# A change to a kernel

A Trainium2 kernel in Tile for eight cores. Each change is traced through the code before it is run; then its result is given, and at the end why.

## The inputs

From the reference program:

~~~python
kernel_name = 'mk_flamingo_gated_d1_seqx_r8_8afc83'
~~~

The reference program's inputs, by name, type and shape, before any split over the cores:

~~~text
x: bfloat16 [32, 56, 128]
ctx_1024: bfloat16 [32, 1500, 128]
g_xattn: bfloat16 [1]
g_ffn: bfloat16 [1]
L0_xattn_Wq: bfloat16 [128, 128]
L0_xattn_bq: bfloat16 [128]
L0_xattn_Wk: bfloat16 [128, 128]
L0_xattn_bk: bfloat16 [128]
L0_xattn_Wv: bfloat16 [128, 128]
L0_xattn_bv: bfloat16 [128]
L0_xattn_Wo: bfloat16 [128, 128]
L0_xattn_bo: bfloat16 [128]
L0_ffn_router_w: bfloat16 [160, 128]
L0_ffn_expert_bias: bfloat16 [160]
L0_ffn_w_gate: bfloat16 [160, 64, 128]
L0_ffn_w_down: bfloat16 [160, 128, 64]
L0_ffn_w_gate_shared: bfloat16 [64, 128]
L0_ffn_w_down_shared: bfloat16 [128, 64]
~~~

## The kernel

This version passes the check below.

~~~python
import numpy as np
import ml_dtypes
import concourse.tile as tile
from concourse import mybir, bass
BF = mybir.dt.bfloat16
F32 = mybir.dt.float32
AF = mybir.ActivationFunctionType
ALU = mybir.AluOpType
NB, T, C, D, H = 4, 56, 1500, 128, 16
KC, CW = 12, 125
HT = 112
NE, NI = 160, 64
NJ = 80
def input_shard_spec():
    c = ("core_a", "core_b", "hbm")
    return {"x": (c, None, None), "ctx_1024": (c, None, None)}
def _consts():
    cb = np.zeros((128, 128 + 2 * T), np.float32)
    cb[:, :128] = np.eye(128)
    for s in range(2):
        for r in range(128):
            if s == 0 or r >= 32:
                cb[r, 128 + s * T + (s * 96 + r) % T] = 1.0
    cf = np.zeros((128, 4 + 64), np.float32)
    for p in range(128):
        cf[p, (p % 32) // 8] = 1.0 / np.sqrt(8.0)
        for s in range(2):
            h = (s * 96 + p) // T
            cf[p, 4 + s * 32 + h * 8:4 + s * 32 + h * 8 + 8] = 1.0
    return cb.astype(ml_dtypes.bfloat16), cf
def kernel(tc, ins, outs):
    nc = tc.nc
    cbn, cfn = _consts()
    cb_d = nc.inline_tensor(cbn, name="cst_bf")
    cf_d = nc.inline_tensor(cfn, name="cst_f32")
    with tc.sbuf_pool(name="sb", bufs=1) as sb, \
            tc.sbuf_pool(name="wk", bufs=2) as wk, \
            tc.tile_pool(name="dr", bufs=1, space=bass.MemoryType.DRAM) as dr, \
            tc.psum_pool(name="ps", bufs=3) as ps, \
            tc.psum_pool(name="ps1", bufs=1) as ps1:
        cst = sb.tile([128, 128 + 2 * T], BF, name="cst")
        cstf = sb.tile([128, 68], F32, name="cstf")
        ident = cst[:, 0:128]
        xs = sb.tile([HT, 2, D], BF, name="xs")
        wkn = sb.tile([128, 128], BF, name="wkn")
        wqT = sb.tile([128, 128], BF, name="wqT")
        wvT = sb.tile([128, 128], BF, name="wvT")
        woT = sb.tile([128, 128], BF, name="woT")
        ctxT = sb.tile([128, NB * C + 16], BF, name="ctxT")
        bqc = sb.tile([128, 1], BF, name="bqc")
        bvc = sb.tile([128, 1], BF, name="bvc")
        mhalf = sb.tile([128, 1], F32, name="mhalf")
        nc.vector.memset(mhalf[:], -0.5)
        warm = sb.tile([128, 1], F32, name="warm")
        nc.scalar.activation(warm[:], mhalf[:], AF.Exp)
        nc.scalar.dma_start(out=xs[:], in_=ins["x"].rearrange("b t d -> (b t) d").rearrange("(h p) d -> p h d", p=HT))
        nc.gpsimd.dma_start(out=cst[:], in_=cb_d[:, :])
        nc.sync.dma_start_transpose(out=wqT[:], in_=ins["L0_xattn_Wq"][:, :])
        cf = ins["ctx_1024"].rearrange("b c d -> (b c) d")
        nc.sync.dma_start_transpose(out=ctxT[:, 0:752], in_=cf[0:752, :])
        nc.scalar.dma_start(out=wkn[:], in_=ins["L0_xattn_Wk"][:, :])
        nc.gpsimd.dma_start(out=cstf[:], in_=cf_d[:, :])
        nc.gpsimd.dma_start(out=bqc[:], in_=ins["L0_xattn_bq"].rearrange("(p o) -> p o", o=1))
        nc.sync.dma_start_transpose(out=wvT[:], in_=ins["L0_xattn_Wv"][:, :])
        for a, b in ((752, 1504), (1504, 3008), (3008, 4512), (4512, 6000)):
            nc.sync.dma_start_transpose(out=ctxT[:, a:b], in_=cf[a:b, :])
        nc.sync.dma_start_transpose(out=woT[:], in_=ins["L0_xattn_Wo"][:, :])
        rwT = sb.tile([128, NE], BF, name="rwT")
        wgsT = sb.tile([128, NI], BF, name="wgsT")
        wdsn = sb.tile([128, NI], BF, name="wdsn")
        wdsT = sb.tile([NI, 128], BF, name="wdsT")
        wgT = sb.tile([128, NE * NI], BF, name="wgT")
        wdn = sb.tile([128, NE, NI], BF, name="wdn")
        wdT = sb.tile([128, NJ, 128], BF, name="wdT")
        nc.sync.dma_start_transpose(out=rwT[:], in_=ins["L0_ffn_router_w"][:, :])
        nc.sync.dma_start_transpose(out=wgsT[:], in_=ins["L0_ffn_w_gate_shared"][:, :])
        nc.sync.dma_start(out=wdsn[:], in_=ins["L0_ffn_w_down_shared"][:, :])
        wg = ins["L0_ffn_w_gate"].rearrange("e i h -> (e i) h")
        wd = ins["L0_ffn_w_down"].rearrange("e h i -> h e i")
        for j in range(4):
            nc.sync.dma_start_transpose(out=wgT[:, j * 2560:(j + 1) * 2560], in_=wg[j * 2560:(j + 1) * 2560, :])
        for j in range(4):
            nc.sync.dma_start(out=wdn[:, j * 40:(j + 1) * 40, :], in_=wd[:, j * 40:(j + 1) * 40, :])
        for j in range(4):
            nc.sync.dma_start_transpose(out=wdT[:, j * 20:(j + 1) * 20, :],
                                        in_=wdn[:, j * 40:(j + 1) * 40, :].rearrange("h e i -> h (e i)"))
        V = sb.tile([CW, NB * KC, 4, 33], BF, name="V")
        tg = sb.tile([128, 2], F32, name="tg")
        def layernorm(src, dst):
            st = wk.tile([HT, 6], F32, name="st")
            mv = wk.tile([HT, 2], F32, name="mv")
            rs = wk.tile([HT, 1], F32, name="rs")
            nc.vector.bn_stats(out=st[:], in_=src)
            nc.vector.bn_aggr(out=mv[:], in_=st[:])
            nc.vector.tensor_scalar(rs[:], mv[:, 1:2], 1e-5, None, ALU.add)
            nc.gpsimd.tensor_tensor(rs[:], rs[:], mhalf[0:HT, :], ALU.pow)
            nc.vector.tensor_scalar(dst, src, mv[:, 0:1], rs[:], ALU.subtract, ALU.mult)
        xn1 = sb.tile([HT, 2, D], BF, name="xn1")
        xnT1 = sb.tile([128, 2, HT], BF, name="xnT1")
        qm = sb.tile([128, NB, 4 * T], BF, name="qm")
        def make_qt(h):
            layernorm(xs[:, h, :], xn1[:, h, :])
            p = ps1.tile([128, HT], BF, name="mt", tag="m")
            nc.tensor.transpose(p[:], xn1[:, h, :], ident[0:HT, 0:HT])
            nc.vector.tensor_copy(xnT1[:, h, :], p[:])
            pq = ps1.tile([128, HT], F32, name="pq", tag="m")
            nc.tensor.matmul(pq[:], lhsT=wqT[:], rhs=xnT1[:, h, :], start=True, stop=True)
            for i in range(2):
                nc.vector.scalar_tensor_tensor(
                    qm[:, 2 * h + i, :].rearrange("p (j t) -> p j t", j=4),
                    pq[:, i * T:(i + 1) * T].unsqueeze(1).to_broadcast([128, 4, T]), bqc[:],
                    cstf[:, 0:4].unsqueeze(2).to_broadcast([128, 4, T]), ALU.add, ALU.mult)
        make_qt(0)
        nc.gpsimd.dma_start(out=bvc[:], in_=ins["L0_xattn_bv"].rearrange("(p o) -> p o", o=1))
        rows = sb.tile([1, 128 + NE], BF, name="rows")
        nc.gpsimd.dma_start(out=rows[:, 0:128], in_=ins["L0_xattn_bo"].rearrange("(o p) -> o p", o=1))
        nc.gpsimd.dma_start(out=rows[:, 128:128 + NE], in_=ins["L0_ffn_expert_bias"].rearrange("(o p) -> o p", o=1))
        gg = sb.tile([128, 2], BF, name="gg")
        nc.gpsimd.dma_start(out=gg[:, 0:1], in_=ins["g_xattn"][:].partition_broadcast(128))
        nc.gpsimd.dma_start(out=gg[:, 1:2], in_=ins["g_ffn"][:].partition_broadcast(128))
        nc.gpsimd.memset(V[:, :, :, 32:33], 1.0)
        ones = sb.tile([1, 128], BF, name="ones")
        nc.gpsimd.memset(ones[:], 1.0)
        nc.gpsimd.memset(ctxT[:, NB * C:], 0.0)
        nc.scalar.activation(tg[:], gg[:], AF.Tanh)
        QT = sb.tile([128, NB, H * T], BF, name="QT")
        def make_q(b):
            pp = [ps.tile([128, 2, 512], F32, name="S", tag="S") for _ in range(2)]
            for g in range(4):
                r = slice(32 * g, 32 * g + 32)
                nc.tensor.matmul(pp[g // 2][:, g % 2, 0:224], lhsT=wkn[r, :], rhs=qm[r, b, :], start=True, stop=True)
            for i in range(2):
                dst = QT[:, b, i * 448:(i + 1) * 448].rearrange("p (a c) -> p a c", a=2)
                if b == 0 and i == 1:
                    nc.scalar.copy(dst, pp[i][:, :, 0:224])
                else:
                    nc.vector.tensor_copy(dst, pp[i][:, :, 0:224])
        def make_v(b, g):
            p = ps1.tile([128, 4, 128], F32, name="pv", tag="m")
            for i in range(4):
                c0 = b * C + (g * 4 + i) * CW
                nc.tensor.matmul(p[:, i, :], lhsT=ctxT[:, c0:c0 + 128], rhs=wvT[:], start=(i == 0), stop=True,
                                 skip_group_check=True)
            k0 = b * KC + g * 4
            nc.vector.tensor_copy(V[:, k0:k0 + 4, :, 0:32],
                                  p[0:CW, :, :].rearrange("p k (g j) -> p k g j", g=4))
        Ss, Es, Os = {}, {}, {}
        def score(b, k):
            p = ps.tile([128, 2, 512], F32, name="S", tag="S")
            c0 = b * C + k * CW
            for a in range(2):
                nc.tensor.matmul(p[:, a, 0:448], lhsT=ctxT[:, c0:c0 + 128], rhs=QT[:, b, a * 448:(a + 1) * 448],
                                 start=True, stop=True)
            Ss[b, k] = p
        def expo(b, k):
            e = wk.tile([128, H * T], BF, name="E", bufs=3)
            p = Ss.pop((b, k))
            nc.scalar.activation(e[0:CW, :].rearrange("p (a c) -> p a c", a=2), p[0:CW, :, 0:448], AF.Exp)
            Es[b, k] = e
        def av(b, k):
            if k == 0:
                Os[b] = ps1.tile([128, 8, 33], F32, name="O", tag="O")
            o, e = Os[b], Es.pop((b, k))
            for g in range(4):
                for s in range(2):
                    c0 = g * 224 + s * 96
                    nc.tensor.matmul(o[:, g * 2 + s, :], lhsT=e[0:CW, c0:c0 + 128], rhs=V[:, b * KC + k, g, :],
                                     start=(k == 0 and g == 0 and s == 0), stop=(k == KC - 1), skip_group_check=True)
        aT = sb.tile([128, 2, HT], BF, name="aT")
        den = sb.tile([128, NB, 8], F32, name="den")
        def finish(b):
            o = Os.pop(b)
            om = wk.tile([128, 2, 4, 32], BF, name="om")
            tmp = wk.tile([128, 4, 2, 32], F32, name="tmp")
            rec = wk.tile([128, 8], F32, name="rec")
            nc.vector.tensor_copy(den[:, b, :], o[:, :, 32])
            nc.vector.reciprocal(rec[:], den[:, b, :])
            o4 = o[:].rearrange("p (g s) j -> p g s j", s=2)
            msk = cstf[:, 4:68].rearrange("p (s j) -> p s j", s=2).unsqueeze(1).to_broadcast([128, 4, 2, 32])
            nc.vector.tensor_tensor(tmp[:], o4[:, :, :, 0:32], msk, ALU.mult)
            nc.vector.tensor_tensor(om[:].rearrange("p s g j -> p g s j"), tmp[:],
                                    rec[:].rearrange("p (g s) -> p g s", s=2).unsqueeze(3).to_broadcast([128, 4, 2, 32]),
                                    ALU.mult)
            pa = ps1.tile([128, T], F32, name="pa", tag="m")
            for s in range(2):
                nc.tensor.matmul(pa[:], lhsT=om[:, s, :, :].rearrange("p g j -> p (g j)"),
                                 rhs=cst[:, 128 + s * T:128 + (s + 1) * T], start=(s == 0), stop=(s == 1))
            nc.vector.tensor_scalar(aT[:, b // 2, (b % 2) * T:(b % 2 + 1) * T], pa[:], bvc[:], None, ALU.add)
        x2 = sb.tile([HT, 2, D], F32, name="x2")
        xT2 = sb.tile([128, 2, 2, HT], BF, name="xT2")
        cbt = sb.tile([128, 2, NJ, HT], BF, name="cbt")
        def boundary(h):
            py = ps1.tile([HT, 128], F32, name="py", tag="m")
            nc.tensor.matmul(py[:], lhsT=aT[:, h, :], rhs=woT[:], start=True, stop=False)
            nc.tensor.matmul(py[:], lhsT=ones[:, 0:HT], rhs=rows[:, 0:128], start=False, stop=True)
            nc.vector.scalar_tensor_tensor(x2[:, h, :], py[:], tg[0:HT, 0:1], xs[:, h, :], ALU.mult, ALU.add)
            xn = wk.tile([HT, D], F32, name="xn")
            hl = wk.tile([HT, 2, D], BF, name="hl")
            layernorm(x2[:, h, :], xn[:])
            nc.vector.tensor_copy(hl[:, 0, :], xn[:])
            nc.vector.tensor_tensor(hl[:, 1, :], xn[:], hl[:, 0, :], ALU.subtract)
            pt = ps1.tile([128, 2, HT], BF, name="pt", tag="m")
            for i in range(2):
                nc.tensor.transpose(pt[:, i, :], hl[:, i, :], ident[0:HT, 0:HT])
            nc.vector.tensor_copy(xT2[:, h, :, :], pt[:])
            pr = ps1.tile([HT, NE], F32, name="pr", tag="m")
            nc.tensor.matmul(pr[:], lhsT=xT2[:, h, 0, :], rhs=rwT[:], start=True, stop=False)
            nc.tensor.matmul(pr[:], lhsT=xT2[:, h, 1, :], rhs=rwT[:], start=False, stop=False)
            nc.tensor.matmul(pr[:], lhsT=ones[:, 0:HT], rhs=rows[:, 128:128 + NE], start=False, stop=True)
            pb = wk.tile([HT, NE], F32, name="pb")
            nc.scalar.activation(pb[:], pr[:], AF.Tanh, scale=0.5)
            nc.vector.tensor_scalar(pb[:], pb[:], 1.0, 0.5, ALU.add, ALU.mult)
            m8 = wk.tile([HT, 8], F32, name="m8")
            nc.vector.max(out=m8[:], in_=pb[:])
            rest = wk.tile([HT, NE], F32, name="rest")
            nc.vector.match_replace(out=rest[:], in_to_replace=m8[:], in_values=pb[:], imm_value=0.0)
            sm = wk.tile([HT, 1], F32, name="sm")
            nc.vector.reduce_sum(out=sm[:], in_=m8[:], axis=mybir.AxisListType.X)
            nc.vector.tensor_scalar(sm[:], sm[:], 1e-9, None, ALU.add)
            rw = wk.tile([HT, 1], F32, name="rw")
            nc.vector.reciprocal(rw[:], sm[:])
            nc.vector.tensor_tensor(rest[:], pb[:], rest[:], ALU.subtract)
            cm = wk.tile([HT, NE], BF, name="cm")
            nc.vector.tensor_scalar(cm[:], rest[:], rw[:], 2.5, ALU.mult, ALU.mult)
            pc = ps1.tile([128, 2, HT], BF, name="pc", tag="m")
            nc.tensor.transpose(pc[:, 0, :], cm[:, 0:128], ident[0:HT, 0:HT])
            nc.tensor.transpose(pc[0:32, 1, :], cm[:, 128:160], ident[0:HT, 0:HT])
            ct = wk.tile([128, 2, HT], BF, name="ct")
            nc.vector.tensor_copy(ct[:, 0, :], pc[:, 0, :])
            nc.vector.tensor_copy(ct[0:32, 1, :], pc[0:32, 1, :])
            cd = dr.tile([2, NJ, HT], BF, name=f"cd{h}")
            cde = cd[:].rearrange("a j t -> j a t")
            nc.gpsimd.dma_start(out=cde[0:64], in_=ct[:, 0, :])
            nc.gpsimd.dma_start(out=cde[64:80], in_=ct[0:32, 1, :])
            for q in range(2):
                for e in range(2):
                    last = nc.gpsimd.dma_start(out=cbt[64 * e:64 * e + 64, h, q * 40:(q + 1) * 40, :],
                                  in_=cd[:][e, q * 40:(q + 1) * 40, :].partition_broadcast(64))
            return last
        h1 = sb.tile([128, 2, NJ * HT + 16], BF, name="h1")
        hs = sb.tile([NI, 2, 128], BF, name="hs")
        nc.gpsimd.memset(h1[:, :, NJ * HT:], 0.0)
        nc.gpsimd.memset(hs[:, :, HT:], 0.0)
        xo = sb.tile([HT, 2, D], BF, name="xo")
        def gate(h, u):
            p = ps.tile([128, 2, 512], F32, name="S", tag="S")
            for i in range(8):
                j = u * 8 + i
                nc.tensor.matmul(p[:, i // 4, (i % 4) * HT:(i % 4 + 1) * HT], lhsT=wgT[:, j * 128:(j + 1) * 128],
                                 rhs=xT2[:, h, 0, :], start=(i % 4 == 0), stop=True, skip_group_check=True)
            nc.scalar.activation(h1[:, h, u * 896:(u + 1) * 896].rearrange("p (a c) -> p a c", a=2),
                                 p[:, :, 0:448], AF.Silu)
            nc.vector.tensor_tensor(h1[:, h, u * 896:(u + 1) * 896], h1[:, h, u * 896:(u + 1) * 896],
                                    cbt[:, h, u * 8:(u + 1) * 8, :].rearrange("p j t -> p (j t)"), ALU.mult)
        def gate_shared(h):
            p = ps1.tile([NI, HT], F32, name="psh", tag="m")
            nc.tensor.matmul(p[:], lhsT=wgsT[:], rhs=xT2[:, h, 0, :], start=True, stop=True)
            nc.scalar.activation(hs[:, h, 0:HT], p[:], AF.Silu)
        Ys = {}
        def down(h, u):
            if u == 0:
                Ys[h] = ps1.tile([128, 128], F32, name="Y", tag="O")
                nc.tensor.matmul(Ys[h][:], lhsT=hs[:, h, :], rhs=wdsT[:], start=True, stop=False)
            for i in range(8):
                j = u * 8 + i
                nc.tensor.matmul(Ys[h][:], lhsT=h1[:, h, j * HT:j * HT + 128], rhs=wdT[:, j, :],
                                 start=False, stop=(j == NJ - 1))
        def final(h):
            nc.vector.scalar_tensor_tensor(xo[:, h, :], Ys[h][0:HT, :], tg[0:HT, 1:2], x2[:, h, :], ALU.mult, ALU.add)
        make_v(0, 0)
        make_q(0)
        units = [(b, k) for b in range(NB) for k in range(KC)]
        score(*units[0])
        score(*units[1])
        for i, (b, k) in enumerate(units):
            expo(b, k)
            if i + 2 < len(units):
                score(*units[i + 2])
            if b == 0 and k == 2:
                make_qt(1)
            if b == 0 and k in (1, 4):
                make_v(0, 1 + k // 4)
            if b + 1 < NB:
                if k in (5, 7, 9):
                    make_v(b + 1, (k - 5) // 2)
                if k == 8:
                    make_q(b + 1)
            av(b, k)
            if k == KC - 1:
                finish(b)
                if b == 0:
                    pw = ps1.tile([NI, 128], BF, name="pw", tag="m")
                    nc.tensor.transpose(pw[:], wdsn[:], ident)
                    nc.vector.tensor_copy(wdsT[:], pw[:])
                if b % 2 == 1:
                    last = boundary(b // 2)
        every = sb.tile([HT, 2, 8, D], BF, name="every")
        ov = outs[0].rearrange("b t d -> (b t) d").rearrange("(r h p) d -> h p r d", r=8, h=2)
        def exchange(h):
            with tc.collective(replica_groups=[list(range(8))], shared_outs=[every[:, h]], sems=1) as cc:
                (recv,) = cc.sems
                cc.remote_dma_broadcast_einops(every[:, h], xo[:, h, :], remote_sem=recv, repeat="R p f -> S p R f")
                cc.wait_inc(recv, 16, acquire=[every[:, h]])
            nc.sync.dma_start(out=ov[h], in_=every[:, h])
        tc.hold_ready_signals([list(range(8))], last.ins)
        for h in range(2):
            gate_shared(h)
            for u in range(10):
                gate(h, u)
                if u > 1:
                    down(h, u - 2)
            down(h, 8)
            down(h, 9)
            final(h)
            exchange(h)
~~~

## The check

Each version is built for the chip and then run in the instruction-level simulator with its race detector on. The run must end, and the outputs must be finite and agree with the reference within bounds. A version can fail by a data race, a semaphore race, a deadlock, NaN or inf, wrong values, a read of memory that it has not written, or a refusal by the build. The simulator fills memory that was never written with NaN and refuses most reads of bytes that still belong to an earlier tile. Tile gives a tile its slot at its first write; tiles of one tag take their slots in the order in which the code first writes them, while other ready work may be reordered; a deadlock over slots is found when the kernel is built.

## Change 1, to the kernel above

~~~diff
--- before.py
+++ after.py
@@ -42,7 +42,8 @@
         cstf = sb.tile([128, 68], F32, name="cstf")
         ident = cst[:, 0:128]
         xs = sb.tile([HT, 2, D], BF, name="xs")
-        wkn = sb.tile([128, 128], BF, name="wkn")
+        wkT = sb.tile([128, 128], BF, name="wkT")
+        kT = sb.tile([128, NB * C + 16], BF, name="kT")
         wqT = sb.tile([128, 128], BF, name="wqT")
         wvT = sb.tile([128, 128], BF, name="wvT")
         woT = sb.tile([128, 128], BF, name="woT")
@@ -55,14 +56,14 @@
         nc.scalar.activation(warm[:], mhalf[:], AF.Exp)
         nc.scalar.dma_start(out=xs[:], in_=ins["x"].rearrange("b t d -> (b t) d").rearrange("(h p) d -> p h d", p=HT))
         nc.gpsimd.dma_start(out=cst[:], in_=cb_d[:, :])
+        cf = ins["ctx_1024"].rearrange("b c d -> (b c) d")
+        nc.sync.dma_start_transpose(out=ctxT[:, 0:512], in_=cf[0:512, :])
+        nc.sync.dma_start_transpose(out=wkT[:], in_=ins["L0_xattn_Wk"][:, :])
         nc.sync.dma_start_transpose(out=wqT[:], in_=ins["L0_xattn_Wq"][:, :])
-        cf = ins["ctx_1024"].rearrange("b c d -> (b c) d")
-        nc.sync.dma_start_transpose(out=ctxT[:, 0:752], in_=cf[0:752, :])
-        nc.scalar.dma_start(out=wkn[:], in_=ins["L0_xattn_Wk"][:, :])
         nc.gpsimd.dma_start(out=cstf[:], in_=cf_d[:, :])
         nc.gpsimd.dma_start(out=bqc[:], in_=ins["L0_xattn_bq"].rearrange("(p o) -> p o", o=1))
         nc.sync.dma_start_transpose(out=wvT[:], in_=ins["L0_xattn_Wv"][:, :])
-        for a, b in ((752, 1504), (1504, 3008), (3008, 4512), (4512, 6000)):
+        for a, b in ((512, 1504), (1504, 3008), (3008, 4512), (4512, 6000)):
             nc.sync.dma_start_transpose(out=ctxT[:, a:b], in_=cf[a:b, :])
         nc.sync.dma_start_transpose(out=woT[:], in_=ins["L0_xattn_Wo"][:, :])
         rwT = sb.tile([128, NE], BF, name="rwT")
@@ -122,19 +123,16 @@
         ones = sb.tile([1, 128], BF, name="ones")
         nc.gpsimd.memset(ones[:], 1.0)
         nc.gpsimd.memset(ctxT[:, NB * C:], 0.0)
-        nc.scalar.activation(tg[:], gg[:], AF.Tanh)
-        QT = sb.tile([128, NB, H * T], BF, name="QT")
-        def make_q(b):
-            pp = [ps.tile([128, 2, 512], F32, name="S", tag="S") for _ in range(2)]
-            for g in range(4):
-                r = slice(32 * g, 32 * g + 32)
-                nc.tensor.matmul(pp[g // 2][:, g % 2, 0:224], lhsT=wkn[r, :], rhs=qm[r, b, :], start=True, stop=True)
-            for i in range(2):
-                dst = QT[:, b, i * 448:(i + 1) * 448].rearrange("p (a c) -> p a c", a=2)
-                if b == 0 and i == 1:
-                    nc.scalar.copy(dst, pp[i][:, :, 0:224])
-                else:
-                    nc.vector.tensor_copy(dst, pp[i][:, :, 0:224])
+        nc.gpsimd.memset(kT[:, NB * C:], 0.0)
+        def make_k(b, g):
+            p = ps1.tile([128, 500], F32, name="pk", tag="m")
+            c0 = b * C + g * 500
+            nc.tensor.matmul(p[:], lhsT=wkT[:], rhs=ctxT[:, c0:c0 + 500], start=True, stop=True)
+            if b == 0 and g == 0:
+                nc.scalar.copy(kT[:, c0:c0 + 256], p[:, 0:256])
+                nc.vector.tensor_copy(kT[:, c0 + 256:c0 + 500], p[:, 256:500])
+            else:
+                nc.vector.tensor_copy(kT[:, c0:c0 + 500], p[:])
         def make_v(b, g):
             p = ps1.tile([128, 4, 128], F32, name="pv", tag="m")
             for i in range(4):
@@ -146,12 +144,17 @@
                                   p[0:CW, :, :].rearrange("p k (g j) -> p k g j", g=4))
         Ss, Es, Os = {}, {}, {}
         def score(b, k):
-            p = ps.tile([128, 2, 512], F32, name="S", tag="S")
-            c0 = b * C + k * CW
-            for a in range(2):
-                nc.tensor.matmul(p[:, a, 0:448], lhsT=ctxT[:, c0:c0 + 128], rhs=QT[:, b, a * 448:(a + 1) * 448],
-                                 start=True, stop=True)
-            Ss[b, k] = p
+            pp = [ps.tile([128, 2, 512], F32, name="S", tag="S") for _ in range(2)]
+            for r in range(2):
+                for i in range(2):
+                    for a in range(2):
+                        g = 2 * a + (r + i) % 2
+                        c0 = b * C + (k + i) * CW
+                        rows = slice(32 * g, 32 * g + 32)
+                        nc.tensor.matmul(pp[i][:, a, (g % 2) * 224:(g % 2 + 1) * 224], lhsT=kT[rows, c0:c0 + 128],
+                                         rhs=qm[rows, b, :], start=(r == 0), stop=True, skip_group_check=True)
+            for i in range(2):
+                Ss[b, k + i] = pp[i]
         def expo(b, k):
             e = wk.tile([128, H * T], BF, name="E", bufs=3)
             p = Ss.pop((b, k))
@@ -267,26 +270,30 @@
                                  start=False, stop=(j == NJ - 1))
         def final(h):
             nc.vector.scalar_tensor_tensor(xo[:, h, :], Ys[h][0:HT, :], tg[0:HT, 1:2], x2[:, h, :], ALU.mult, ALU.add)
+        make_k(0, 0)
+        pairs = [(b, k) for b in range(NB) for k in range(0, KC, 2)]
+        score(*pairs[0])
         make_v(0, 0)
-        make_q(0)
-        units = [(b, k) for b in range(NB) for k in range(KC)]
-        score(*units[0])
-        score(*units[1])
-        for i, (b, k) in enumerate(units):
+        for i, (b, k) in enumerate(pairs):
             expo(b, k)
-            if i + 2 < len(units):
-                score(*units[i + 2])
+            expo(b, k + 1)
+            if b == 0 and k in (0, 4):
+                make_k(0, 1 + k // 4)
+            if i + 1 < len(pairs):
+                score(*pairs[i + 1])
+            av(b, k)
+            av(b, k + 1)
             if b == 0 and k == 2:
                 make_qt(1)
-            if b == 0 and k in (1, 4):
+                nc.scalar.activation(tg[:], gg[:], AF.Tanh)
+            if b == 0 and k in (0, 4):
                 make_v(0, 1 + k // 4)
             if b + 1 < NB:
-                if k in (5, 7, 9):
-                    make_v(b + 1, (k - 5) // 2)
-                if k == 8:
-                    make_q(b + 1)
-            av(b, k)
-            if k == KC - 1:
+                if k in (2, 4, 6):
+                    make_k(b + 1, (k - 2) // 2)
+                if k in (6, 8, 10):
+                    make_v(b + 1, (k - 6) // 2)
+            if k == KC - 2:
                 finish(b)
                 if b == 0:
                     pw = ps1.tile([NI, 128], BF, name="pw", tag="m")
~~~

### Trace

1. The hunks, in order.
 - Tiles: `wkn` goes; `wkT` [128,128] and `kT` [128, 6016] BF arrive.
 - Loads: ctxT is transposed in pieces 0:512, 512:1504 and onward. `wkT` is a DMA transpose on sync, and the scalar load of `wkn` goes.
 - `QT` and `make_q` go; a memset of the `kT` tail and `make_k` (tag m, 500 fp32 columns) come. The Tanh of `gg` moves.
 - `score` now writes two tag-S tiles with eight 32-row matmuls.
 - The main loop runs over 24 pairs, with make_k, make_v, make_qt and finish re-timed.

2. Loads. `ctxT[:, 0:512]` followed by `(512, 1504)` leaves no gap, and the row counts 512 and 992 are multiples of 16. All transposes stay on sync, so there is one transpose stream. `make_k(0, 0)` reads 0:500, inside the first piece. `make_v(0, 0)` reads up to 375+128 = 503, also inside it. `make_k(0, 1)` reads 500:1000 across two pieces, and Tile tracks both writers.

3. Is the algebra kept? Before, `lhsT=wkn[r, :]` gave the sum over o in a group of Wk[o,c]·q[o], which was then multiplied by the context. Now `lhsT=wkT[:]`, with wkT holding Wk transposed, gives kT[o,c]. The score then contracts `kT[rows, ...]` with `qm[rows, b, :]` over the same 32 rows. With `g = 2 * a + (r + i) % 2`, the column is a·448 + (g%2)·224 = g·224, which is what `av` reads at `g * 224 + s * 96`. The head mask in `qm` is unchanged. The bf16 rounding moves from QT to kT, at similar size.

4. Does each 128-column window of `kT` have its bytes?
 - score(0,0) reads 0:128 and 125:253, from make_k(0,0).
 - score(0,2) reads 250:378 and 375:503. Columns 500..502 come from make_k(0,1), which `if b == 0 and k in (0, 4)` places before the score.
 - score(0,6) reads to 1003. It is issued at k=4, after make_k(0,2).
 - score(0,10) reads to 1503 and needs make_k(1,0), issued at k=2; the score is issued at k=8.
 - For later batches, all three make_k calls are done by k=6, before score(b+1,0) at k=10.
 - The last window is 5875:6003, and `memset(kT[:, NB * C:], 0.0)` covers 6000:6016.
 No window precedes its writer.

5. V timing. av(0,4) needs make_v(0,1), issued at k=0. av(0,8) needs make_v(0,2), issued at k=4. For b+1 the calls at k = 6, 8, 10 give groups 0, 1, 2 before the next batch. make_qt(1) at (0,2) fills `qm` for batches 2 and 3 long before score(2,0).

6. PSUM space. S has 3 slots of two banks, and tags m and O have one bank each: eight in all. `pk` is 2000 bytes, one bank. In make_k(0,0) a ScalarE copy and a VectorE copy read that one bank; the Trainium skill's PSUM page says that two engines' reads in one bank and quadrant collide. Tile serializes two-engine pairs within one tensor's bank, so this closes.

7. Slot cycle? Tiles are numbered 0, 1, 2, ... on three slots. score(0,0) takes 0 and 1. score(0,2) takes 2 and 3, where 3 waits for expo of tile 0, already written earlier in the code. In general score p+1 takes 2p+2 and 2p+3, waiting on expos 2p-1 and 2p, whose scores precede them. E has three buffers: expo of tile 3 waits for av of tile 0, which precedes the next score on TensorE. av needs only earlier expos and V. The O slot for av(1,0) waits for finish(0)'s reads, whose matmul on tag m needs no later S tile. No cycle appears.

8. Accumulate bits. In bank a of `pp[i]`, r=0 writes one half with start, clearing the bank's bits. r=1 writes the other 224 columns without start, where the bits are clear, so it overwrites. Every partition is written since M = 128. Expo reads `p[0:CW, :, 0:448]`, both halves. Even if ready work is reordered, r=1 must follow r=0 in its bank for this to hold; Tile keeps queue order for two TensorE writes to one bank.

9. Different row tiles in one bank. Listing (row group, tile, bank): m1 (0,0,0), m2 (2,0,1), m3 (1,1,0), m4 (3,1,1), m5 (1,0,0), m6 (3,0,1), m7 (0,1,0), m8 (2,1,1). Bank (0,0) gets row groups 0 then 1. Row tiles may not write a bank at the same time, and Tile gives only queue order here. Can m1 and m5 overlap? m3 sits on row group 1 between them, so m5 streams behind m3. The Trainium skill's TensorE page has matmuls starting and ending in program order, so m1 ends no later than m3. The same holds for m2/m6 via m4, m3/m7 via m1 (row group 0), and m4/m8 via m2. For the last two the separating matmul comes before the first writer: m7 waits for m1, not m3. m3 starts about 8 ns after m1, while m5 and m6 stream a whole further matmul before m7 in start order only.

10. Correction to step 9. m7 must start after m5, and m5 starts only after m3 leaves row group 1. m7 therefore starts after m3 ends. Likewise m8 starts after m6, which starts after m4. All four pairs are separated in written order.

11. Can the order change? `pp[1]` may wait for a slot (expo 2p) while m5 and m6 on `pp[0]` are ready. If the scheduler hoists m5 before m3, m1 and m5 would be adjacent on row groups 0 and 1 in one bank, a possible conflict. Whether the scheduler hoists it, or emits the wait in place, is not shown by the printed lines. This stays a risk and is not a finding.

12. Operands and space. Rows start at 0/32/64/96 on both operands, which are legal row tiles. SBUF grows by 12032 - 7168 = 4864 bytes. The large tiles come to about 184.5 KB and `wk` to about 15 KB, against about 208 KiB, so it fits. The local `rows` slice in `score` shadows the tile only there; `boundary` still sees the tile. The Tanh of `gg` follows its DMAs and precedes `boundary`, the first reader of `tg`.

13. Weighing. Data flow, bits, slots and space close. The riskiest access is the second row tile's write in `start=(r == 0)`; the rotation `(r + i) % 2` keeps it behind a matmul of the same row group in written order. A bank conflict through reordering is the one remaining way to fail. The forecast is a pass with real doubt.

Verdict before the run: it passes the check (chance of passing: 60 in 100).

### Result

The version failed with a data race.

~~~text
concourse.bass_interp.WorkerRaceCondition: Worker process crashed during simulation: 1 (exit code 1), 2 (exit code 1), 3 (exit code 1), 4 (exit code 1), 5 (exit code 1), 6 (exit code 1), 7 (exit code 1), 8 (exit code 1)
Worker 1 raised bass_rust.PsumBankConflict: PSUM bank conflict (core 0): PE WRITE(S_204) and the earlier PE WRITE(S_204) both use PSUM bank 0, partitions 0-31, and nothing orders them: the earlier instruction is PE instruction #8 and engine PE is only synchronized with PE instructions through #6. PSUM collision: two Tensor Engine matmuls from different row tiles (stationary operands at SBUF partitions 0 and 32, tiling mode 32x128) write the same PSUM bank quadrant (partitions 0-127 and 0-127) without ordering. The PE array runs different row tiles of one tiling mode concurrently; on trn2 this  [cut]
Prior Instruction I-206 :  PE Matmult out=[dt.float32@S_204_set:[[1024, 128], [1, 224]]] in=[dt.bfloat16@qm_162_set:[[896, 32], [1, 224]], dt.bfloat16@kT_112_set:[[6016, 32], [1, 128]]] start_tensor_calc=True stop_tensor_calc=True tile_size=(32, 128) tile_position=(0, 0) ldweights=False  layer=timed_kernel
Current Instruction I-210 :  PE Matmult out=[dt.float32@S_204_set+224:[[1024, 128], [1, 224]]] in=[dt.bfloat16@qm_162_set+28672:[[896, 32], [1, 224]], dt.bfloat16@kT_112_set+192512:[[6016, 32], [1, 128]]] start_tensor_calc=False stop_tensor_calc=True tile_size=(32, 128) tile_position=(32, 0) ldweights=False  layer=timed_kernel
Prior Instruction Traceback:
File "kernel.py", line 275, in kernel
score(*pairs[0])
File "kernel.py", line 154, in score
nc.tensor.matmul(pp[i][:, a, (g % 2) * 224:(g % 2 + 1) * 224], lhsT=kT[rows, c0:c0 + 128],
~~~

## Trying a fix

I-206 and I-210 write bank 0 of one `S` tile. In `score`, I-206 is r=0, i=0, a=0: g=0, operands at partition 0, columns 0:224. I-210 is r=1, i=0, a=0: g=1, partition 32, columns from 224. PE is synchronized only through #6, while I-206 is #8. The rotation `(r + i) % 2` puts another matmul between them, but that is queue order, not a wait. The changed `score` therefore puts two row tiles in every bank. A repair can keep one row group per bank. Four groups and four banks per pair allow it: bank g takes both chunks of its group, 224 columns each. `expo` and `av` must follow that layout: one `E` tile per pair, group stride 448, chunk stride 224. No 128-column window crosses a block, since 96+128=224.

~~~diff
--- before.py
+++ after.py
@@ -146,18 +146,19 @@
         def score(b, k):
             pp = [ps.tile([128, 2, 512], F32, name="S", tag="S") for _ in range(2)]
-            for r in range(2):
+            for j in range(2):
                 for i in range(2):
                     for a in range(2):
-                        g = 2 * a + (r + i) % 2
+                        g = 2 * j + a
                         c0 = b * C + (k + i) * CW
                         rows = slice(32 * g, 32 * g + 32)
-                        nc.tensor.matmul(pp[i][:, a, (g % 2) * 224:(g % 2 + 1) * 224], lhsT=kT[rows, c0:c0 + 128],
-                                         rhs=qm[rows, b, :], start=(r == 0), stop=True, skip_group_check=True)
+                        nc.tensor.matmul(pp[j][:, a, i * 224:(i + 1) * 224], lhsT=kT[rows, c0:c0 + 128],
+                                         rhs=qm[rows, b, :], start=(i == 0), stop=True, skip_group_check=True)
             for i in range(2):
                 Ss[b, k + i] = pp[i]
         def expo(b, k):
-            e = wk.tile([128, H * T], BF, name="E", bufs=3)
+            e = Es[b, k - 1] if k % 2 else wk.tile([128, 2 * H * T], BF, name="E", bufs=2)
             p = Ss.pop((b, k))
-            nc.scalar.activation(e[0:CW, :].rearrange("p (a c) -> p a c", a=2), p[0:CW, :, 0:448], AF.Exp)
+            nc.scalar.activation(e[0:CW, (k % 2) * 896:(k % 2 + 1) * 896].rearrange("p (a c) -> p a c", a=2),
+                                 p[0:CW, :, 0:448], AF.Exp)
             Es[b, k] = e
         def av(b, k):
@@ -167,5 +168,5 @@
             for g in range(4):
                 for s in range(2):
-                    c0 = g * 224 + s * 96
+                    c0 = g * 448 + (k % 2) * 224 + s * 96
                     nc.tensor.matmul(o[:, g * 2 + s, :], lhsT=e[0:CW, c0:c0 + 128], rhs=V[:, b * KC + k, g, :],
                                      start=(k == 0 and g == 0 and s == 0), stop=(k == KC - 1), skip_group_check=True)
~~~

Each bank now has one row tile, as the former `make_q` had; a reused slot waits for its `expo`. The i=1 matmul finds clear bits at columns 224:448 and overwrites. `E` grows from 3·1792 to 2·3584 bytes, 1792 more against roughly 13 KB free. Its reuse waits for the `av` calls two pairs back, so no slot cycle appears. A hidden numeric or scheduling fault in the rest of the change remains the main doubt. Chance of passing: 86 in 100.

The patched version passed the check.

The pass confirms that one row group per bank removes the conflict; the patched version was not run on a chip. It cures the fault and adds no order between row tiles. It gives up the separate S tile per chunk: `av` of either chunk now needs both `expo` calls of its pair, and `E` has two pair buffers instead of three single ones. The eight 32-row matmuls per pair of chunks, four to each S tile, remain.

## Why change 1 failed

The deciding rule stands in the message and in the Trainium skill's PSUM page: different row tiles may not write one PSUM bank at once, and software must order them. Disjoint columns do not help, since the rule goes by bank and quadrant. Before the change, `score` used all 128 rows of `ctxT`, and `make_q` gave each 32-row group its own bank through `pp[g // 2][:, g % 2, 0:224]`.

On a chip, two such writes at once raise an error or give wrong sums. Whether the intervening row-group-1 matmul keeps them apart there is unclear (not run).

The trace in hindsight. Step 9 found the right rule and the right pair, m1 and m5, and then closed it with "m5 streams behind m3". That turned the in-order start and end of matmuls into an ordering between row tiles. The PSUM page asks for synchronization there, and the printed `score` has no wait or reader between the two writes. Step 10 extended the same inference to all four pairs.

Step 8's line "Tile keeps queue order for two TensorE writes to one bank" answers its question about the accumulate bits. It does not settle the bank question of step 9, because queue order does not suffice across row tiles.

Step 11 sought the danger in a hoist of m5. The traceback names `score(*pairs[0])`, whose two tiles take slots that are still free, so the slot wait that step 11 gave as the reason for a hoist is absent there. No hoist is needed for the fault, since the written order has no wait between the two writes either. Step 13 therefore went wrong in calling reordering "the one remaining way to fail".

The patched version has no bank in `score` shared by two row tiles. The two matmuls that share a bank there are of one row group, so the doubt of step 11 goes with it.

To carry over. When a change splits a contraction into row tiles, list for each PSUM bank the start partitions of its stationary operands. If two of one tiling mode differ in the same quadrant of the bank without a wait or an explicit drain between the writes, do not count program order, or a matmul of the same row group in between, as the ordering.
